# Two-layer linear-attention and token-mix block with top-1 expert routing

A Trainium2 kernel in raw Bass, and a series of changes to it. Each change is traced through the code, then its result is given.

The kernel runs two layers over 32 token tiles in eight groups of four: layer 0 is a linear-attention part and layer 1 a token-mix part, each followed by routed experts. Each group's rows are normalised, routed by an argmax over the experts, and sent by indirect DMA from Pool into a sorted DRAM table. The experts then work through 39 slots of 128 sorted rows: SP loads `xs`, the DVE normalises, PE transposes and multiplies, ACT and the DVE apply the ReLU, and Pool scatters `ys` back to token order. The last groups of a layer are routed while the first slots run. Every engine has its own program, and counting semaphores such as `rs2`, `s_xsn`, `s_ye`, `s_ys` and `s_sct` order the shared SBUF buffers and PSUM banks.

## The inputs

The reference program's inputs, by name, type and shape:

~~~text
L0_attn_a_x: float32 [4, 1024, 128]
L0_attn_a_W_q: float32 [128, 64]
L0_attn_a_W_k: float32 [128, 64]
L0_attn_a_W_v: float32 [128, 64]
L0_attn_a_W_o: float32 [64, 128]
L0_attn_b_time_decay: float32 [128]
L0_attn_b_time_mix_k: float32 [128]
L0_attn_b_time_mix_v: float32 [128]
L0_attn_b_time_mix_r: float32 [128]
L0_attn_b_Wk: float32 [128, 128]
L0_attn_b_Wv: float32 [128, 128]
L0_attn_b_Wr: float32 [128, 128]
L0_attn_b_Wo: float32 [128, 128]
L0_ffn_router_W: float32 [128, 8]
L0_ffn_router_b: float32 [8]
L0_ffn_W1: float32 [8, 128, 512]
L0_ffn_b1: float32 [8, 512]
L0_ffn_W2: float32 [8, 512, 128]
L0_ffn_b2: float32 [8, 128]
~~~

## The kernel

This version passes the check below. Parts that the changes do not touch are left out, as marked.

~~~python
from contextlib import ExitStack
import concourse.bass as bass
from concourse import mybir
ALU = mybir.AluOpType
ACT = mybir.ActivationFunctionType
F32 = mybir.dt.float32
BF16 = mybir.dt.bfloat16
I32 = mybir.dt.int32
AX_X = mybir.AxisListType.X
P = 128
GT = 4
EPS = 1e-5
ROUND = 16582912.0
NB = 3
ND = 16
NW = 4
RW = 132
RSTD = P
MEAN = P + 1
GATE = P + 2
IDC = P + 3
NOWHERE = 65536
NORM_BATCHES = [[0], [1], [2, 3], [4, 5], [6, 7]]
MIX_NORM_BATCHES = [[0], [1], [2], [3], [4], [5], [6, 7]]
ROUTE_BATCHES = [[g] for g in range(8)]
STAGES = [(3, 9), (6, 12), (7, 18)]
CHOOSE_AT, COUNT_AT, PLACE_AT, TABLE_AT = 3, 5, 5, 7
TABLE_STEPS = (3, 1, 2)
ALL, WIDE = 9, 13
def after(eng, sem, n):
    if n > 0:
        eng.wait_ge(sem, n)
def batch_of(batches, g):
    return next(b for b, groups in enumerate(batches) if g in groups)
def batch_ending(batches, g):
    return next((b for b, groups in enumerate(batches) if groups[-1] == g), None)
def hybrid_block(nc, x, w_q, w_k, w_v, w_o, time_decay, mix_v, mix_r, rw_v, rw_r, rw_o,
                 router_w, router_b, w1b, w2, b2, out):
    B, T, D = x.shape
    H = w_q.shape[1]
    E, _, W1C = w1b.shape
    DF = w2.shape[1]
    assert D == P and 2 * H == P
    TOK = B * T
    NT = TOK // P
    NG = NT // GT
    assert T // P // GT == 2
    assert NORM_BATCHES[-1][-1] == ROUTE_BATCHES[-1][-1] == NG - 1
    C = DF // P
    ST = NT + E - 1
    GW = GT * P
    YC = P + 1 + E
    VC = H + E
    KC = VC + H
    LASTB = len(ROUTE_BATCHES) - 1
    LASTG = NG - 1
# ... lines 57 to 60 left out
    CAP = TOK + P
    CAPT = CAP // P
    SPARE = E - 1
    SR = E * CAP + SPARE * P
    x_tok = x.rearrange("b t d -> (b t) d")
    out_tok = out.rearrange("b t d -> (b t) d")
    sorted_rows = [nc.dram_tensor(f"sorted{l}", [SR, RW], F32).ap() for l in range(2)]
    sorted_tiles = [a.rearrange("(n p) w -> n p w", p=P) for a in sorted_rows]
    x_mid = nc.dram_tensor("x_mid", [TOK, D], F32).ap()
    x_src = [x_tok, x_mid]
    x_new = [x_mid, out_tok]
    with ExitStack() as ctx:
        def sb(name, shape, dt=F32):
            return ctx.enter_context(nc.sbuf_tensor(name, shape, dt))
        def sem(name):
            return ctx.enter_context(nc.semaphore(name))
        def psum(name, shape):
            return ctx.enter_context(nc.psum_tensor(name, shape, F32))
# ... lines 79 to 154 left out
        top = sb("top", [P, NT])
        oh = sb("oh", [P, NT, E], BF16)
        posb = [sb(f"posb{b}", [P, GT * len(groups) + 1, E]) for b, groups in enumerate(ROUTE_BATCHES)]
        pick = sb("pick", [P, NT, E])
        place = sb("place", [P, NT], I32)
        ntile = sb("ntile", [1, len(STAGES), 2, E])
        gone = sb("gone", [1, len(STAGES), E + 1])
# ... lines 162 to 164 left out
        cover = sb("cover", [1, len(STAGES), E + 1])
        taken = sb("taken", [1, len(STAGES), E])
        past = sb("past", [1, ST, E])
        prod = sb("prod", [1, ST, E])
        skip = sb("skip", [1, ST])
        ends = sb("ends", [1, E], I32)
        etab = sb("etab", [1, ST], I32)
        rtab = sb("rtab", [1, ST], I32)
        pad = sb("pad", [P, RW])
        pad16 = sb("pad16", [16, P // 16, RW])
        xs = [sb(f"xs{b}", [P, RW]) for b in range(ND)]
        xsn = [sb(f"xsn{b}", [P, D]) for b in range(NB)]
        xsT = [sb(f"xsT{b}", [P, P]) for b in range(NB)]
        w1all = sb("w1all", [P, E, W1C])
        w1s = [sb(f"w1s{b}", [P, W1C]) for b in range(NW)]
        hT = [sb(f"hT{b}", [P, C, P]) for b in range(NB)]
        ys = [sb(f"ys{b}", [P, D]) for b in range(ND)]
        s_const = sem("s_const")
        s_memset = sem("s_memset")
# ... lines 184 to 194 left out
        BOTH = "st1 rs1 xn xT xTe st2 ve2 rs2 lead oh pos posb place xnew lgs".split()
        AS = {n: sem(f"a_{n}") for n in BOTH + ("qkp vp rel v phi z zq kvT kv scores am upd state o oe y "
                                                "dmax rden lold lnew").split()}
        BS = {n: sem(f"b_{n}") for n in BOTH + "xnd scan mix sig vm x2T x2Te logits lnew".split()}
        s_le = [sem(f"s_le{l}") for l in range(2)]
        s_gate = [sem(f"s_gate{l}") for l in range(2)]
        s_route = [sem(f"s_route{l}") for l in range(2)]
        s_table = [sem(f"s_table{l}") for l in range(2)]
        s_etab = [sem(f"s_etab{l}") for l in range(2)]
        s_ends = [sem(f"s_ends{l}") for l in range(2)]
        s_gone = [sem(f"s_gone{l}") for l in range(2)]
        s_pad = sem("s_pad")
        s_spare = sem("s_spare")
        s_fill = [sem(f"s_fill{l}") for l in range(2)]
        s_sent = [[sem(f"s_sent{l}{s}") for s in range(len(STAGES))] for l in range(2)]
        s_xs = [sem(f"s_xs{b}") for b in range(ND)]
        s_w1all = sem("s_w1all")
        s_w1 = sem("s_w1")
        s_sct = [sem(f"s_sct{b}") for b in range(ND)]
        s_xsn = sem("s_xsn")
        s_xsT = sem("s_xsT")
        s_xsTe = sem("s_xsTe")
        s_hA = sem("s_hA")
        s_hD = sem("s_hD")
        s_rA = sem("s_rA")
        s_rD = sem("s_rD")
        s_pre = sem("s_pre")
        s_ye = sem("s_ye")
        s_ys = sem("s_ys")
        def stage_of_batch(b):
            return next(s for s, (last, _) in enumerate(STAGES) if b <= last)
        def stage_slots(s):
            first = sum(n for _, n in STAGES[:s])
            return range(first, first + STAGES[s][1])
        def stage_of_slot(i):
            return next(s for s in range(len(STAGES)) if i in stage_slots(s))
        def rows_of_stage(s):
            return GT * sum(len(groups) for b, groups in enumerate(ROUTE_BATCHES) if stage_of_batch(b) == s)
        def tiles(g):
            return slice(g * GT, (g + 1) * GT)
        def span(groups):
            return slice(groups[0] * GT, (groups[-1] + 1) * GT)
        def val(t):
            return rows[:, t, 0:D]
        def column(c, t):
            return rows[:, t, c:c + 1].rearrange("p t o -> p (t o)")
        def per_tile(a, n):
            return a.unsqueeze(2).to_broadcast([P, n, E])
        def dmas(l, i, nbuf):
            return 16 * (l * len(range(i % nbuf, ST, nbuf)) + i // nbuf + 1)
        def ring_total(l, b, nbuf):
            return 16 * l * len(range(b, ST, nbuf))
        def in_16(a):
            return a.rearrange("(p r) w -> p r w", p=16)
        def on_act(i):
            return C if i < ALL else C // 2 + 1 if i < WIDE else C // 2
        def shared(l, i):
            return l * (ST - ALL) + max(0, i + 1 - ALL)
        def entry(eng, name, table, i, last):
            r = eng.alloc_register(name)
            eng.reg_load(r, table[0:1, i:i + 1])
            return eng.snap(r, donate=True, min_val=0, max_val=last)
        def opens_stage(i):
            return i == stage_slots(stage_of_slot(i))[0]
        def x2_bank(g):
            return bank[1] if g == LASTG else bank[3]
        def fill_rows(eng, l, e):
            r = entry(eng, f"end_{l}_{e}", ends, e, E * CAP - P)
            eng.dma_start(in_16(sorted_rows[l][bass.ds(r, P), :]), pad16[:]).then_inc(s_fill[l], 16)
        block = ctx.enter_context(nc.Block())
        @block.sync
        def _(sp):
            def load_x(l, g):
                src = x_src[l].rearrange("(n p) d -> p n d", p=P)
                sp.dma_start(rows[:, tiles(g), 0:D], src[:, tiles(g), :]).then_inc(s_x_in[g], 16)
            def load_xs(l, i):
                after(sp, s_sct[i % ND], dmas(l, i, ND) - 16)
                r = entry(sp, f"tile_{l}_{i}", rtab, i, SR // P - 1)
                sp.dma_start(xs[i % ND][:], sorted_tiles[l][bass.ds(r, 1)].rearrange("o p w -> (o p) w")
                             ).then_inc(s_xs[i % ND], 16)
            for l in range(2):
                load_x(l, 0)
# ... lines 277 to 302 left out
                for s in range(len(STAGES)):
# ... lines 304 to 309 left out
                    sp.wait_ge(s_etab[l], 2 * (s + 1))
                    sp.wait_ge(s_sent[l][s], 16 * (rows_of_stage(s) + (l == 0 and s == 0)))
                    for i in stage_slots(s):
                        load_xs(l, i)
                for b in range(ND):
                    sp.wait_ge(s_sct[b], ring_total(l + 1, b, ND))
        @block.gpsimd
        def _(pool):
            nc.gpsimd.memset(neg_half[:], -0.5)
            nc.gpsimd.memset(ident[:], 0.0)
            nc.gpsimd.memset(center[:], -1.0 / P)
            nc.gpsimd.memset(ones_col[:], 1.0).then_inc(s_memset, 1)
            pool.wait_ge(s_memset, 1)
            nc.gpsimd.affine_select(out=ident[:], in_=ident[:], compare_op=ALU.not_equal, fill=1.0, base=0,
                                    pattern=[[-1, P]], channel_multiplier=1)
            nc.gpsimd.affine_select(out=center[:], in_=center[:], compare_op=ALU.not_equal, fill=1.0 - 1.0 / P,
                                    base=0, pattern=[[-1, P]], channel_multiplier=1).then_inc(s_const, 1)
            def late_constants():
                nc.gpsimd.memset(causal[:], 1.0)
                nc.gpsimd.memset(before[:], 1.0)
                nc.gpsimd.memset(ones_bf[:], 1.0)
                nc.gpsimd.memset(pad[:, 0:IDC], 0.0)
                nc.gpsimd.memset(pad[:, IDC:IDC + 1].bitcast(I32), NOWHERE)
                nc.gpsimd.memset(pad16[:, :, 0:IDC], 0.0)
                nc.gpsimd.memset(pad16[:, :, IDC:IDC + 1].bitcast(I32), NOWHERE).then_inc(s_pad, 1)
                pool.wait_ge(s_pad, 1)
                nc.gpsimd.affine_select(out=causal[:], in_=causal[:], compare_op=ALU.is_ge, fill=0.0, base=0,
                                        pattern=[[1, P]], channel_multiplier=-1)
                nc.gpsimd.affine_select(out=before[:], in_=before[:], compare_op=ALU.is_gt, fill=0.0, base=0,
                                        pattern=[[1, P]], channel_multiplier=-1)
                nc.gpsimd.iota(rev8[:], pattern=[[-1, E]], base=E, channel_multiplier=0,
                               allow_small_or_imprecise_dtypes=True)
                nc.gpsimd.iota(cap8[:], pattern=[[CAP, E]], base=0, channel_multiplier=0,
                               allow_small_or_imprecise_dtypes=True)
                nc.gpsimd.iota(capt8[:], pattern=[[CAPT, E]], base=0, channel_multiplier=0,
                               allow_small_or_imprecise_dtypes=True)
                for s, (_, slots) in enumerate(STAGES):
                    first = stage_slots(s)[0]
                    nc.gpsimd.iota(slot_i[:, first:first + slots], pattern=[[1, slots]], base=0,
                                   channel_multiplier=0, allow_small_or_imprecise_dtypes=True)
                nc.gpsimd.iota(column(IDC, slice(0, NT)).bitcast(I32), pattern=[[P, NT]], base=0,
                               channel_multiplier=1).then_inc(s_const, 1)
            def scales(S, b):
                groups = (MIX_NORM_BATCHES if S is BS else NORM_BATCHES)[b]
                t = span(groups)
                n = GT * len(groups)
                pool.wait_ge(S["st1"], 2 * (groups[-1] + 1))
                if S is BS:
                    nc.gpsimd.tensor_scalar(nmean1[:, t], mv1[:, t, 0], -1.0, None, ALU.mult)
                nc.gpsimd.tensor_scalar(veps1[:, t], mv1[:, t, 1], EPS, None, ALU.add).then_inc(S["rs1"], 1)
                pool.wait_ge(S["rs1"], 3 * b + 1)
                nc.gpsimd.tensor_tensor(rstd1[:, t], veps1[:, t], neg_half[:, 0:n], ALU.pow).then_inc(S["rs1"], 1)
                pool.wait_ge(S["rs1"], 3 * b + 2)
                if S is AS:
                    nc.gpsimd.tensor_tensor(std1[:, t], veps1[:, t], rstd1[:, t], ALU.mult).then_inc(S["rs1"], 1)
                else:
                    nc.gpsimd.tensor_tensor(nmr1[:, t], nmean1[:, t], rstd1[:, t], ALU.mult).then_inc(S["rs1"], 1)
            def row_scales(S, b):
                groups = ROUTE_BATCHES[b]
                t = span(groups)
                n = GT * len(groups)
                pool.wait_ge(S["ve2"], b + 1)
                nc.gpsimd.tensor_tensor(column(RSTD, t), veps2[:, t], neg_half[:, 0:n], ALU.pow).then_inc(S["rs2"], 1)
            def z_dot_q(g):
                p = g % 2
                pool.wait_ge(AS["z"], g + 1)
                pool.wait_ge(AS["phi"], g + 1)
                after(pool, AS["y"], g - 1)
                nc.gpsimd.tensor_tensor(op[p][0:H, :], zT[p][:], qk[p][0:H, :], ALU.mult).then_inc(AS["zq"], 1)
            def old_logits(g):
                pool.wait_ge(AS["kv"], g + 1)
                pool.wait_ge(AS["rs1"], 3 * (batch_of(NORM_BATCHES, g) + 1))
                nc.gpsimd.tensor_tensor(lold[:, tiles(g)], kv[g % 2][:, :, H:VC], per_tile(std1[:, tiles(g)], GT),
                                        ALU.mult).then_inc(AS["lold"], 1)
            def rows_ready(l, S, g):
                b = batch_of(ROUTE_BATCHES, g)
                pool.wait_ge(S["xnew"], g + 1)
                pool.wait_ge(S["rs2"], b + 1)
                pool.wait_ge(s_gate[l], 2 * (b + 1))
                pool.wait_ge(S["place"], b + 1)
            def send_tile(l, t):
                b = batch_of(ROUTE_BATCHES, t // GT)
                pool.indirect_dma_start(sorted_rows[l], bass.IndirectOffsetOnAxis(ap=place[:, t:t + 1], axis=0),
                                        rows[:, t, :], None).then_inc(s_sent[l][stage_of_batch(b)], 16)
            def send(l, S, g, half=None):
                if half != 1:
                    rows_ready(l, S, g)
                for t in range(g * GT + (GT // 2 if half == 1 else 0), (g + 1) * GT - (GT // 2 if half == 0 else 0)):
                    send_tile(l, t)
            def scatter(l, i):
                b = i % ND
                pool.wait_ge(s_ys, l * ST + i + 1)
                pool.indirect_dma_start(x_new[l], bass.IndirectOffsetOnAxis(ap=xs[b][:, IDC:IDC + 1].bitcast(I32),
                                                                            axis=0),
                                        ys[b][:], None, bounds_check=last_token, oob_is_err=False
                                        ).then_inc(s_sct[b], 16)
            def experts(l):
                row_scales((AS, BS)[l], LASTB)
                for i in range(ST):
                    scatter(l, i)
                    if i == PLACE_AT:
                        for g in ROUTE_BATCHES[LASTB]:
                            send(l, (AS, BS)[l], g)
            def first_indirect():
                pool.indirect_dma_start(x_new[0], bass.IndirectOffsetOnAxis(ap=pad[:, IDC:IDC + 1].bitcast(I32), axis=0),
                                        pad[:, 0:P], None, bounds_check=last_token, oob_is_err=False
                                        ).then_inc(s_sent[0][0], 16)
            r_last = pool.alloc_register("last_token")
            pool.reg_mov(r_last, TOK - 1)
            last_token = pool.snap(r_last, min_val=0, max_val=TOK - 1)
            scales(AS, 0)
            scales(AS, 1)
            late_constants()
            for b in range(2, len(NORM_BATCHES) - 1):
                scales(AS, b)
            first_indirect()
            for k in range(NG + 1):
                if k == 2:
                    scales(AS, len(NORM_BATCHES) - 1)
                after(pool, AS["oh"], k - 2)
                if 0 <= k - 1 < NG:
                    z_dot_q(k - 1)
                if k == NG:
                    send(0, AS, k - 4, 1)
                if k - 2 >= 0:
                    old_logits(k - 2)
                    row_scales(AS, k - 2)
                if 4 <= k < NG:
                    send(0, AS, k - 4, 1)
                if k - 3 >= 0:
                    send(0, AS, k - 3, 0)
            send(0, AS, LASTG - 2, 1)
            old_logits(LASTG)
            send(0, AS, LASTG - 1)
            experts(0)
            for b in range(5):
                scales(BS, b)
            for k in range(NG + 1):
                if 0 <= k - 1 < LASTB:
                    row_scales(BS, k - 1)
                if k == 1:
                    scales(BS, 5)
                if k == 3:
                    scales(BS, 6)
                if k - 2 >= 0:
                    send(1, BS, k - 2)
            experts(1)
        @block.scalar
        def _(act):
            act.dma_start(wraw[:, 0:H], w_q).then_inc(s_wattn, 16)
            act.dma_start(wraw[:, H:2 * H], w_k).then_inc(s_wattn, 16)
            act.dma_start(wraw[:, 2 * H:3 * H], w_v).then_inc(s_wattn, 16)
            act.dma_start(wraw[:, 3 * H:3 * H + E], router_w).then_inc(s_wattn, 16)
            def fetch_table(function):
                act.wait_ge(s_memset, 1)
                nc.scalar.activation(unread[:], neg_half[:], function)
            def norm(S, g):
                p = g % 2
                b = batch_of(MIX_NORM_BATCHES if S is BS else NORM_BATCHES, g)
                act.wait_ge(S["rs1"], 3 * b + (2 if S is AS else 3))
                after(act, S["xT"], g - 1)
                for j in range(GT // 2 if S is BS and g == 0 else GT):
                    t = g * GT + j
                    if S is AS:
# ... lines 474 to 478 left out
            def evac_xT(S, g, read):
                act.wait_ge(S["xT"], g + 1)
                after(act, S[read], g - 1)
                nc.scalar.copy(xnT[g % 2][:], bank[0][:]).then_inc(S["xTe"], 1)
            def lexp(l, S, b):
                t = span(ROUTE_BATCHES[b])
                act.wait_ge(S["lead"], b + 1)
                nc.scalar.activation(le[:, t], ld[:, t], ACT.Exp).then_inc(s_le[l], 1)
            def row_veps(S, b):
                t = span(ROUTE_BATCHES[b])
                act.wait_ge(S["st2"], 2 * (ROUTE_BATCHES[b][-1] + 1))
                nc.scalar.activation(veps2[:, t], column(GATE, t), ACT.Copy, bias=EPS).then_inc(S["ve2"], 1)
            def phi_parts(g):
# ... lines 492 to 495 left out
            def evac_v(g):
                act.wait_ge(AS["vp"], g + 1)
                after(act, AS["kvT"], g - 1)
                nc.scalar.copy(vT[g % 2][:], bank[2][0:VC, :]).then_inc(AS["v"], 1)
# ... lines 500 to 506 left out
            def evac_o(g):
                act.wait_ge(AS["o"], g + 1)
                after(act, AS["y"], g - 1)
                nc.scalar.copy(op[g % 2][H:P, :], bank[5][H:P, :]).then_inc(AS["oe"], 1)
            def turned_weights():
                act.wait_ge(s_wc_pe, 2)
                nc.scalar.copy(woT[:], bank[3][:, 0:H]).then_inc(s_wc_act, 1)
            def router_weights():
                act.wait_ge(s_wc_pe, 3)
                nc.scalar.copy(wox[H:P, D + 1:YC], bank[3][H:P, H:H + E]).then_inc(s_wc_act, 1)
# ... lines 517 to 558 left out
            def evac_x2T(g):
                act.wait_ge(BS["x2T"], g + 1)
                after(act, BS["logits"], g - 1)
                nc.scalar.copy(x2T[g % 2][:], x2_bank(g)[:]).then_inc(BS["x2Te"], 1)
# ... lines 563 to 586 left out
            def experts(l):
                def evac_xs(i):
                    act.wait_ge(s_xsT, l * ST + i + 1)
                    nc.scalar.copy(xsT[i % NB][:], bank[0][:, 0:P]).then_inc(s_xsTe, 1)
                def relu(i):
                    act.wait_ge(s_hA, l * ST + i + 1)
                    for c in range(on_act(i)):
                        last = nc.scalar.activation(hT[i % NB][:, c], bank[2 + i % 2][:, c * P:(c + 1) * P], ACT.Relu,
                                                    bias=w1s[i % NW][:, DF + c:DF + c + 1])
                    last.then_inc(s_rA, 1)
                evac_xs(0)
                if l == 0:
                    copy_w1(0, 1)
                evac_xs(1)
                relu(0)
                if l == 1:
                    evac_x2T(LASTG)
                copy_w1(l, 2)
                for i in range(ST):
                    if i + 2 < ST:
                        evac_xs(i + 2)
                    if i + 1 < ST:
                        relu(i + 1)
                    if i == 0:
                        lexp(l, (AS, BS)[l], LASTB - 1)
                    if i == 1:
                        row_veps((AS, BS)[l], LASTB)
                    if i == CHOOSE_AT + 1:
                        lexp(l, (AS, BS)[l], LASTB)
                    if i + 3 < ST:
                        copy_w1(l, i + 3)
            fetch_table(ACT.Exp)
            norm(AS, 0)
            act.wait_ge(s_wc_pe, 1)
            nc.scalar.copy(wc[:], bank[1][:, 0:3 * H + E]).then_inc(s_wc_act, 1)
# ... lines 622 to 638 left out
        def _(dve):
            def moments(S, w, g):
                done = S[("st1", "st2")[w - 1]]
                stats = (stats1, stats2)[w - 1]
                for t in range(g * GT, (g + 1) * GT):
                    last = nc.vector.bn_stats(stats[:, t], val(t))
                last.then_inc(done, 1)
                dve.wait_ge(done, 2 * g + 1)
                for t in range(g * GT, (g + 1) * GT):
                    to = mv1[:, t] if w == 1 else rows[:, t, MEAN:MEAN + 2]
                    last = nc.vector.bn_aggr(to, stats[:, t])
                last.then_inc(done, 1)
            def first_moments(l, g):
                dve.wait_ge(s_x_in[g], 16 * (l + 1))
                moments((AS, BS)[l], 1, g)
            def choose(l, S, b, half=None):
                t = span(ROUTE_BATCHES[b])
                n = GT * len(ROUTE_BATCHES[b])
# ... lines 657 to 667 left out
            def logits_of(l, S, b, t, n, step):
                dve.wait_ge(S["rs2"], b + 1)
                if l == 0:
                    dve.wait_ge(AS["lold"], ROUTE_BATCHES[b][-1] + 1)
                    step(nc.vector.tensor_tensor(lsum[:, t], lnew[:, t], lold[:, t], ALU.add))
                    sums = lsum[:, t]
# ... lines 674 to 676 left out
                else:
                    dve.wait_ge(S["logits"], ROUTE_BATCHES[b][-1] + 1)
                    sums = bank[6][:, 0:n * E].rearrange("p (j e) -> p j e", e=E)
                nc.vector.tensor_tensor(ls[:, t], sums, per_tile(column(RSTD, t), n), ALU.mult
# ... lines 681 to 685 left out
            def argmax_of(S, b, t, n, rev, step):
# ... lines 687 to 692 left out
                nc.vector.tensor_tensor(oh[:, t], rev, per_tile(top[:, t], n), ALU.is_equal).then_inc(S["oh"], 1)
            def placed(l, S, b):
                t = span(ROUTE_BATCHES[b])
                n = GT * len(ROUTE_BATCHES[b])
                counts = bank[1] if b >= LASTB - 1 else (attn_counts, bank[7])[l]
                dve.wait_ge(S["pos"], b + 1)
                so_far = cap8[:] if b == 0 else posb[b - 1][:, GT * len(ROUTE_BATCHES[b - 1])]
                nc.vector.tensor_tensor(posb[b][:], counts[:, 0:(n + 1) * E].rearrange("p (j e) -> p j e", e=E),
                                        so_far.unsqueeze(1).to_broadcast([P, n + 1, E]), ALU.add
                                        ).then_inc(S["posb"], 1)
                dve.wait_ge(S["posb"], 2 * b + 1)
                nc.vector.tensor_tensor(pick[:, t], posb[b][:, 0:n], oh[:, t], ALU.mult).then_inc(S["posb"], 1)
                dve.wait_ge(s_le[l], b + 1)
                nc.vector.tensor_reduce(sm[:, t], le[:, t], AX_X, ALU.add).then_inc(s_gate[l], 1)
                dve.wait_ge(S["posb"], 2 * b + 2)
                with nc.allow_low_precision(reason="whole numbers below 2**24"):
                    nc.vector.tensor_reduce(place[:, t], pick[:, t], AX_X, ALU.add).then_inc(S["place"], 1)
                dve.wait_ge(s_gate[l], 2 * b + 1)
                nc.vector.reciprocal(column(GATE, t), sm[:, t]).then_inc(s_gate[l], 1)
                if b == LASTB:
                    nc.vector.tensor_copy(ends[:], posb[b][0:1, n]).then_inc(s_ends[l], 1)
            outs = pair6[:, :, 0:2 * YC].rearrange("p b (j c) -> p b j c", c=YC)
            def by_bank(a):
                return a.rearrange("p (b j) -> p b j", b=2)
# ... lines 717 to 723 left out
            def add_attention(g):
# ... lines 725 to 729 left out
                for j in range(GT):
                    v = val(g * GT + j)
                    last = nc.vector.scalar_tensor_tensor(out=v, in0=outs[:, j // 2, j % 2, 0:D],
                                                          scalar=rden[:, g * GT + j:g * GT + j + 1], in1=v,
                                                          op0=ALU.mult, op1=ALU.add)
                last.then_inc(AS["xnew"], 1)
            def mask_scores(g):
                dve.wait_ge(AS["scores"], g + 1)
# ... lines 738 to 763 left out
            def attn_slot(k):
# ... lines 765 to 772 left out
                if 0 <= k - 2:
                    dve.wait_ge(AS["xnew"], k - 1)
                    moments(AS, 2, k - 2)
                if 0 <= k - 1 < LASTG:
# ... lines 777 to 809 left out
            def add_mix(g):
# ... lines 811 to 818 left out
                v = rows[:, tiles(g), 0:D]
                nc.vector.tensor_tensor(v, v, tm[:], ALU.add).then_inc(BS["xnew"], 1)
            def mix_slot(k):
                if 0 <= k - 1:
# ... lines 823 to 827 left out
                if 0 <= k - 1:
                    dve.wait_ge(BS["xnew"], k)
                    moments(BS, 2, k - 1)
                if k + 1 < NG:
# ... lines 832 to 841 left out
                if k == LASTG - 1:
                    slot_table(1, 0, (0, 1, 2))
            def keep_logits():
                dve.wait_ge(BS["logits"], NG)
                nc.vector.tensor_copy(lnew[:, tiles(LASTG)], bank[5][:, 0:GT * E].rearrange("p (j e) -> p j e", e=E)
                                      ).then_inc(BS["lnew"], 1)
            def whole_tiles():
                half = (P - 1) / 2 / P
                for i in range(2):
                    nc.vector.tensor_scalar(whole8[:, i], capt8[:], -1.0, (-half, half)[i], ALU.mult, ALU.add)
            def slot_table(l, s, parts):
# ... lines 853 to 861 left out
                def per_slot(a):
                    return a.unsqueeze(1).to_broadcast([1, count, E])
# ... lines 864 to 874 left out
                if 1 in parts:
# ... lines 876 to 881 left out
                    with nc.allow_low_precision(reason="whole numbers below 2**24"):
                        nc.vector.tensor_reduce(etab[:, i], past[:, i, 0:E - 1], AX_X, ALU.add).then_inc(s_etab[l], 1)
                if 2 in parts:
                    step(nc.vector.tensor_tensor(prod[:, i], past[:, i], per_slot(jump[:, s]), ALU.mult))
# ... lines 886 to 908 left out
                    src = (bank[6][:, 0:P], bank[7][:, P:2 * P])[w]
                    share = (0.5, 1.0)[w]
                    nc.vector.tensor_scalar(wx[:, w], src, vec[:, 1 + w:2 + w], share, ALU.mult, ALU.mult)
                    last = nc.vector.tensor_scalar(wp[:, w], src, mix_c[:, w:w + 1], share, ALU.mult, ALU.mult)
                last.then_inc(s_setup_dve, 1)
            def experts(l):
                def norm_rows(i):
                    b = i % ND
                    dve.wait_ge(s_xs[b], dmas(l, i, ND))
                    if i == NB:
                        dve.wait_ge(s_xsT, l * ST + 1)
                    nc.vector.tensor_scalar(xsn[i % NB][:], xs[b][:, 0:D], xs[b][:, MEAN:MEAN + 1],
                                            xs[b][:, RSTD:RSTD + 1], ALU.subtract, ALU.mult).then_inc(s_xsn, 1)
                def hidden(i):
                    b = i % ND
                    e = entry(dve, f"b2_{l}_{i}", etab, i, E - 1)
                    if i == 0:
                        dve.wait_ge(s_xsn, l * ST + 1)
                    else:
                        dve.wait_ge(s_pre, l * ST + i)
                    nc.vector.scalar_tensor_tensor(out=xs[b][:, 0:D],
                                                   in0=b2b[:, bass.ds(e, 1), :].rearrange("p o d -> p (o d)"),
                                                   scalar=xs[b][:, GATE:GATE + 1], in1=xs[b][:, 0:D],
                                                   op0=ALU.mult, op1=ALU.add).then_inc(s_pre, 1)
                    if on_act(i) == C:
                        return
                    dve.wait_ge(s_hD, shared(l, i))
                    for c in range(on_act(i), C):
                        f = (c - on_act(i)) * P
                        last = nc.vector.tensor_scalar(hT[i % NB][:, c], bank[4 + i % 2][:, f:f + P],
                                                       w1s[i % NW][:, DF + c:DF + c + 1], 0.0, ALU.add,
                                                       ALU.max)
                    last.then_inc(s_rD, 1)
                def add_y(i):
                    b = i % ND
                    dve.wait_ge(s_ye, l * ST + i + 1)
                    if i == ST - 1:
                        dve.wait_ge(s_pre, l * ST + i + 1)
                    nc.vector.scalar_tensor_tensor(out=ys[b][:], in0=bank[6 + i % 2][:, 0:P],
                                                   scalar=xs[b][:, GATE:GATE + 1], in1=xs[b][:, 0:D],
                                                   op0=ALU.mult, op1=ALU.add).then_inc(s_ys, 1)
                S = (AS, BS)[l]
                final = len(STAGES) - 1
                dve.wait_ge(s_w2, 16 * (1 + E))
                if l == 0:
                    denominators(LASTG)
                    add_attention(LASTG)
                    norm_rows(0)
                else:
                    norm_rows(0)
                    add_mix(LASTG)
                norm_rows(1)
                hidden(0)
                norm_rows(2)
                choose(l, S, LASTB - 1)
                for i in range(ST):
                    if i + 3 < ST:
                        norm_rows(i + 3)
                    if i + 1 < ST:
                        hidden(i + 1)
                    add_y(i)
                    if i == 0:
                        if l == 1:
                            keep_logits()
                        placed(l, S, LASTB - 1)
                        dve.wait_ge(S["xnew"], NG)
                        moments(S, 2, LASTG)
                    if i == 1:
                        slot_table(l, 0, (3,))
                        slot_table(l, 1, (0,))
                    if i == 2:
                        slot_table(l, 1, (1, 2))
                    if i == TABLE_AT - 1:
                        slot_table(l, 1, (3,))
                    if i == CHOOSE_AT:
                        choose(l, S, LASTB, 0)
                    if i == CHOOSE_AT + 1:
                        choose(l, S, LASTB, 1)
                    if i == PLACE_AT:
                        placed(l, S, LASTB)
                    if TABLE_AT <= i < TABLE_AT + 3:
                        slot_table(l, final, (i - TABLE_AT,))
# ... lines 991 to 1015 left out
        def _(pe):
            def weights():
                pe.wait_ge(s_const, 1)
                pe.wait_ge(s_wattn, 16 * 4)
                nc.tensor.matmul(bank[1][:, 0:3 * H + E], center[:], wraw[:], start=True, stop=True
                                 ).then_inc(s_wc_pe, 1)
            def turn_output_weights():
                pe.wait_ge(s_wo, 16 * 3)
                nc.tensor.transpose(bank[3][:, 0:H], wo_lo[:], ident[0:H, 0:H]).then_inc(s_wc_pe, 1)
            def router_weights():
                pe.wait_ge(s_wc_act, 2)
                nc.tensor.matmul(bank[3][H:P, H:H + E], woT[:], wc[:, 3 * H:3 * H + E], start=True, stop=True
                                 ).then_inc(s_wc_pe, 1)
            def transpose_x(S, g):
# ... lines 1030 to 1035 left out
                last.then_inc(S["xT"], 1)
            def count(S, b, to):
                t = span(ROUTE_BATCHES[b])
                n = GT * len(ROUTE_BATCHES[b])
                pe.wait_ge(S["oh"], b + 1)
                after(pe, S["posb"], 2 * b - 1)
                nc.tensor.matmul(to[:, 0:n * E], before[:], oh[:, t].rearrange("p j e -> p (j e)"), start=True,
                                 stop=False, skip_group_check=True)
                for j in range(n):
                    o = oh[:, t.start + j:t.start + j + 1].to_broadcast([P, n - j, E])
                    last = nc.tensor.matmul(to[:, E * (j + 1):E * (n + 1)].rearrange("p (i e) -> p i e", e=E),
                                            ones_bf[:], o, start=False, stop=(j == n - 1), skip_group_check=True)
                last.then_inc(S["pos"], 1)
# ... lines 1049 to 1056 left out
            def project_v(g):
                after(pe, AS["v"], g)
                nc.tensor.matmul(bank[2][0:VC, :], wc[:, 2 * H:3 * H + E], xnT[g % 2][:], start=True, stop=True
                                 ).then_inc(AS["vp"], 1)
# ... lines 1061 to 1125 left out
            def warm_up(n):
                pe.wait_ge(s_const, 1)
                for _ in range(n):
                    nc.tensor.matmul(bank[4][:, 0:P], ident[:], ident[:], start=True, stop=True)
            def keep_clock(n):
                for _ in range(n):
                    nc.tensor.matmul(bank[0][:], ident[:], w2s[:, 0].rearrange("f c d -> f (c d)"), start=True, stop=True)
            def attn_slot(k):
# ... lines 1134 to 1151 left out
                if 3 <= k < NG:
                    pe.wait_ge(AS["xnew"], k - 1)
                    count(AS, k - 3, attn_counts)
                if 0 <= k - 1:
# ... lines 1156 to 1158 left out
                if k == NG:
                    pe.wait_ge(AS["xnew"], k - 1)
                    count(AS, k - 3, attn_counts)
                if k < NG:
                    project_v(k)
            def mix_to(g, j):
                return mix_pair[g % 2][:, j // 2, 2 * P * (j % 2):2 * P * (j % 2 + 1)]
# ... lines 1166 to 1180 left out
            def transpose_x2(g):
                pe.wait_ge(BS["xnew"], g + 1)
                after(pe, BS["x2Te"], g)
                for j in range(GT):
                    last = nc.tensor.transpose(x2_bank(g)[:, j * P:(j + 1) * P], val(g * GT + j), ident[:])
                last.then_inc(BS["x2T"], 1)
            def logits(g):
                pe.wait_ge(BS["x2Te"], g + 1)
                to = bank[5] if g == LASTG else bank[6]
                if g < LASTG:
                    after(pe, BS["lgs"], g)
                for j in range(GT):
                    last = nc.tensor.matmul(to[:, E * j:E * (j + 1)],
                                            x2T[g % 2][:, j * P:(j + 1) * P], wc[:, 3 * H:3 * H + E],
                                            start=True, stop=True)
                last.then_inc(BS["logits"], 1)
            def mix_slot(k):
                if k == 0:
# ... lines 1199 to 1208 left out
                if 2 <= k < LASTG:
                    count(BS, k - 2, bank[7])
                if 0 <= k - 1:
                    transpose_x2(k - 1)
                mix_scan(k, 1)
                if k == LASTG:
                    count(BS, k - 2, bank[7])
            def setup_transposes():
                pe.wait_ge(s_wmix, 16 * 6)
                nc.tensor.transpose(bank[7][:, 0:P], rwo[:], ident[:])
                nc.tensor.transpose(bank[7][:, P:2 * P], rwr[:], ident[:]).then_inc(s_setup_pe, 1)
            def setup_product():
                pe.wait_ge(s_setup_dve, 1)
                nc.tensor.matmul(bank[6][:, 0:P], rwv[:], rwoT[:], start=True, stop=True).then_inc(s_setup_pe, 1)
            def experts(l):
                S = (AS, BS)[l]
                def turn(i):
                    pe.wait_ge(s_xsn, l * ST + i + 1)
                    nc.tensor.transpose(bank[0][:, 0:P], xsn[i % NB][:], ident[:]).then_inc(s_xsT, 1)
                def first(i):
                    pe.wait_ge(s_xsTe, l * ST + i + 1)
                    for half, ready in ((0, s_hA), (1, s_hD)):
                        if half == 1 and on_act(i) == C:
                            continue
                        first_c, n = ((0, on_act(i)), (on_act(i), C - on_act(i)))[half]
                        for c in range(n):
                            f = (first_c + c) * P
                            mm = nc.tensor.matmul(bank[2 + 2 * half + i % 2][:, c * P:(c + 1) * P],
                                                  w1s[i % NW][:, f:f + P], xsT[i % NB][:], start=True, stop=True)
                        mm.then_inc(ready, 1)
                def second(i):
                    if opens_stage(i):
                        pe.wait_ge(s_etab[l], 2 * stage_of_slot(i) + 1)
                    after(pe, s_ys, l * ST + i - 1)
                    e = entry(pe, f"w2_{l}_{i}", etab, i, E - 1)
                    pe.wait_ge(s_rA, l * ST + i + 1)
                    for c in range(C):
                        if c == on_act(i):
                            pe.wait_ge(s_rD, shared(l, i))
                        mm = nc.tensor.matmul(bank[6 + i % 2][:, 0:P], hT[i % NB][:, c],
                                              w2s[:, bass.ds(e, 1), c, :].rearrange("p o d -> p (o d)"),
                                              start=(c == 0), stop=(c == C - 1))
                    mm.then_inc(s_ye, 1)
                if l == 0:
                    project_out(LASTG)
                    keep_clock(3)
                turn(0)
                if l == 0:
                    pe.wait_ge(AS["v"], NG)
                    first(0)
                else:
                    pe.wait_ge(BS["vm"], LASTG)
                    first(0)
                turn(1)
                if l == 1:
                    transpose_x2(LASTG)
                for i in range(ST):
                    if i + 1 < ST:
                        if l == 1 and i + 1 == 3:
                            pe.wait_ge(BS["lnew"], 1)
                        first(i + 1)
                    if i + 2 < ST:
                        turn(i + 2)
                    if i == COUNT_AT:
                        count(S, LASTB, bank[1])
                    if i == 0:
                        if l == 0:
                            pe.wait_ge(AS["xnew"], NG)
                            pe.wait_ge(AS["lnew"], NG)
                        else:
                            pe.wait_ge(BS["lgs"], LASTB)
                    second(i)
                    if i == 0:
                        if l == 1:
                            logits(LASTG)
                        count(S, LASTB - 1, bank[1])
            warm_up(12)
            weights()
            warm_up(5)
            transpose_x(AS, 0)
            warm_up(3)
            for k in range(NG + 1):
                attn_slot(k)
                if k == 0:
# ... lines 1293 to 1305 left out
_INS = ['L0_attn_a_x', 'L0_attn_a_W_q', 'L0_attn_a_W_k', 'L0_attn_a_W_v', 'L0_attn_a_W_o',
# ... lines 1307 to 1309 left out
def kernel(**inputs):
# ... lines 1311 to 1319 left out
    for name in _INS:
        a = _np.ascontiguousarray(inputs[name])
        arrays[f"in_{name}"] = a
        args.append(nc.dram_tensor(f"in_{name}", a.shape, _mybir.dt.from_np(a.dtype), kind="ExternalInput").ap())
    out = nc.dram_tensor("out", inputs['L0_attn_a_x'].shape, _mybir.dt.float32, kind="ExternalOutput").ap()
# ... lines 1325 to 1328 left out
~~~

## The check

Each version is built for the chip and then run in the instruction-level simulator with its race detector on. The run must end, and the outputs must be finite and agree with the reference within bounds. A version can fail by a data race (a PSUM bank conflict among them), a semaphore race, a deadlock, NaN or inf, wrong values, a read of memory that it has not written, or a refusal by the build. The simulator fills memory that was never written with NaN and refuses most reads of bytes that still belong to an earlier tile.

## Change 1, to the kernel above

~~~diff
--- before.py
+++ after.py
@@ -1,3 +1,4 @@
+import itertools
 from contextlib import ExitStack
 import concourse.bass as bass
 from concourse import mybir
@@ -26,6 +27,7 @@
 STAGES = [(3, 9), (6, 12), (7, 18)]
 CHOOSE_AT, COUNT_AT, PLACE_AT, TABLE_AT = 3, 5, 5, 7
 TABLE_STEPS = (3, 1, 2)
+PAUSE = 320
 ALL, WIDE = 9, 13
 def after(eng, sem, n):
     if n > 0:
@@ -171,6 +173,7 @@
         etab = sb("etab", [1, ST], I32)
         rtab = sb("rtab", [1, ST], I32)
         pad = sb("pad", [P, RW])
+        idle_row = sb("idle_row", [1, PAUSE])
         pad16 = sb("pad16", [16, P // 16, RW])
         xs = [sb(f"xs{b}", [P, RW]) for b in range(ND)]
         xsn = [sb(f"xsn{b}", [P, D]) for b in range(NB)]
@@ -204,6 +207,7 @@
         s_ends = [sem(f"s_ends{l}") for l in range(2)]
         s_gone = [sem(f"s_gone{l}") for l in range(2)]
         s_pad = sem("s_pad")
+        s_pause = sem("s_pause")
         s_spare = sem("s_spare")
         s_fill = [sem(f"s_fill{l}") for l in range(2)]
         s_sent = [[sem(f"s_sent{l}{s}") for s in range(len(STAGES))] for l in range(2)]
@@ -403,13 +407,19 @@
                                                                             axis=0),
                                         ys[b][:], None, bounds_check=last_token, oob_is_err=False
                                         ).then_inc(s_sct[b], 16)
+            def pause(n):
+                after(pool, s_pause, n)
+                nc.gpsimd.memset(idle_row[:], 0.0).then_inc(s_pause, 1)
             def experts(l):
-                row_scales((AS, BS)[l], LASTB)
+                pauses = itertools.count(l * (ST + GT))
                 for i in range(ST):
+                    pause(next(pauses))
                     scatter(l, i)
                     if i == PLACE_AT:
-                        for g in ROUTE_BATCHES[LASTB]:
-                            send(l, (AS, BS)[l], g)
+                        rows_ready(l, (AS, BS)[l], LASTG)
+                        for t in range(LASTG * GT, NT):
+                            pause(next(pauses))
+                            send_tile(l, t)
             def first_indirect():
                 pool.indirect_dma_start(x_new[0], bass.IndirectOffsetOnAxis(ap=pad[:, IDC:IDC + 1].bitcast(I32), axis=0),
                                         pad[:, 0:P], None, bounds_check=last_token, oob_is_err=False
@@ -451,7 +461,11 @@
                     scales(BS, 5)
                 if k == 3:
                     scales(BS, 6)
-                if k - 2 >= 0:
+                if k == NG:
+                    send(1, BS, k - 2, 0)
+                    row_scales(BS, LASTB)
+                    send(1, BS, k - 2, 1)
+                elif k - 2 >= 0:
                     send(1, BS, k - 2)
             experts(1)
         @block.scalar
@@ -609,7 +623,7 @@
                         relu(i + 1)
                     if i == 0:
                         lexp(l, (AS, BS)[l], LASTB - 1)
-                    if i == 1:
+                    if i == l:
                         row_veps((AS, BS)[l], LASTB)
                     if i == CHOOSE_AT + 1:
                         lexp(l, (AS, BS)[l], LASTB)
@@ -966,10 +980,13 @@
                         norm_rows(i + 3)
                     if i + 1 < ST:
                         hidden(i + 1)
+                    if i == 0 and l == 0:
+                        dve.wait_ge(S["xnew"], NG)
+                        moments(S, 2, LASTG)
+                        placed(l, S, LASTB - 1)
                     add_y(i)
-                    if i == 0:
-                        if l == 1:
-                            keep_logits()
+                    if i == 0 and l == 1:
+                        keep_logits()
                         placed(l, S, LASTB - 1)
                         dve.wait_ge(S["xnew"], NG)
                         moments(S, 2, LASTG)
@@ -1277,10 +1294,11 @@
                             pe.wait_ge(AS["lnew"], NG)
                         else:
                             pe.wait_ge(BS["lgs"], LASTB)
+                    if i == 0 and l == 0:
+                        count(S, LASTB - 1, bank[1])
                     second(i)
-                    if i == 0:
-                        if l == 1:
-                            logits(LASTG)
+                    if i == 0 and l == 1:
+                        logits(LASTG)
                         count(S, LASTB - 1, bank[1])
             warm_up(12)
             weights()
~~~

Pool memsets paced by s_pause precede each scatter and last-group send, row_scales leaves experts and is called in layer 1's send loop, and layer 0's first-slot count, moments and placed move earlier. Two things are to be checked: whether rs2 reaches LASTB + 1 in both AS and BS, and whether each s_pause wait equals the memsets already issued.

For `AS`, the loop calls `row_scales(AS, k - 2)` for k from 2 to 8: batches 0 to 6, seven increments of `rs2`. The call in `experts` is gone and `send(0, AS, LASTG - 1)` stays whole. For `BS`, `row_scales(BS, k - 1)` gives batches 0 to 6 and the branch `k == NG` gives batch 7, so that count reaches 8. `AS["rs2"]` ends at 7.

Each `pause` adds one to `s_pause`. `experts(0)` makes 39 + 4 = 43 of them, counting from 0, and `experts(1)` counts from 43, so every wait equals the memsets already issued. This place holds.

At `i == CHOOSE_AT`, slot 3, the DVE has run `add_y(3)` and enters `choose(l, S, LASTB, 0)`, where `logits_of` waits for `rs2` 8. No write of batch 7 is left to raise it. `s_ys` stands at 4, so Pool stops in `scatter(0, 4)`, which wants 5 from `add_y(4)`, behind the `choose`. PE's `turn(7)` wants `norm_rows(7)`, also behind it, and ACT's last `lexp` waits for `lead` 8, for which batch 7 must first be chosen. The kernel deadlocks.

Verdict: it deadlocks.

Result: the version deadlocked.

~~~text
DeadlockException: Deadlock detected!
simulate(): machine quiescent with 8 timeline(s) still parked — deadlock:
  Core 0: DVE is stuck at I-3667 (EventSemaphore, just before kernel.py:686): a_rs2 (Sem127) is 7 and must be >= 8. Everything found on this core that adds to it has run; PL I-1000 (TensorTensor, kernel.py:376) is the last in program order.
  Core 0: SP is stuck at I-231 (TensorLoad, kernel.py:259): s_sct4 (Sem226) is 0 and must be >= 16. PL I-1054 (DMACopy, kernel.py:406) would add 16, but PL is stuck at it; 5 more instructions would add to it.
  Core 0: PE is stuck at I-6091 (Matmult, kernel.py:1244): s_xsn (Sem238) is 7 and must be >= 8. DVE I-3677 (TensorScalarPtr, kernel.py:934) would add 1, but comes 6 instructions after I-3667, where DVE is stuck; 70 more instructions would add to it.
[cut]
~~~

## Change 2, to the kernel above

~~~diff
--- before.py
+++ after.py
@@ -942,8 +942,8 @@
                 def add_y(i):
                     b = i % ND
                     dve.wait_ge(s_ye, l * ST + i + 1)
-                    if i == ST - 1:
-                        dve.wait_ge(s_pre, l * ST + i + 1)
+                    dve.wait_ge(s_pre, l * ST + i + 1)
+                    after(dve, s_sct[b], dmas(l, i, ND) - 16)
                     nc.vector.scalar_tensor_tensor(out=ys[b][:], in0=bank[6 + i % 2][:, 0:P],
                                                    scalar=xs[b][:, GATE:GATE + 1], in1=xs[b][:, 0:D],
                                                    op0=ALU.mult, op1=ALU.add).then_inc(s_ys, 1)
@@ -1224,6 +1224,7 @@
                 S = (AS, BS)[l]
                 def turn(i):
                     pe.wait_ge(s_xsn, l * ST + i + 1)
+                    after(pe, s_xsTe, l * ST + i)
                     nc.tensor.transpose(bank[0][:, 0:P], xsn[i % NB][:], ident[:]).then_inc(s_xsT, 1)
                 def first(i):
                     pe.wait_ge(s_xsTe, l * ST + i + 1)
~~~

add_y now waits on s_pre in every slot and on s_sct for its ring buffer, and turn waits on s_xsTe for the preceding slot. Two things are to be checked: whether the s_sct count add_y(i) awaits is reached by scatters that do not depend on that add_y, and whether evac_xs(i - 1) can raise s_xsTe without PE work placed after turn(i).

`add_y(i)` awaits `dmas(l, i, ND) - 16` on `s_sct[b]`: 16 for each earlier slot of buffer `b` over both layers, and none for slots 0 to 15 of layer 0. SP's `load_xs(l, i)` awaits that very count before its load, and the DVE's `norm_rows(i)`, which stands ahead of `add_y(i)`, awaits that load through `s_xs`. The DVE has therefore already passed the needed scatters, and none of them depends on this `add_y`. The `s_pre` wait asks for `l * ST + i + 1`. `hidden(i + 1)`, also ahead of `add_y(i)`, asks for the same number, and the last slot already had the wait.

`turn(i)` now awaits `l * ST + i` on `s_xsTe`. For i of 1 and more, `first(i - 1)` stands before it on PE and waits for exactly that value, so `evac_xs(i - 1)` has finished without any PE work placed after `turn(i)`. For `turn(0)` the count is 0 in layer 0, where `after` emits nothing. In layer 1 it is 39, which `first(38)` of layer 0 awaited. None of the added waits can park an engine, and the orders stay.

Verdict: it passes the check.

Result: the version passed the check.

## Change 3, to the kernel above

~~~diff
--- before.py
+++ after.py
@@ -1,3 +1,4 @@
+import itertools
 from contextlib import ExitStack
 import concourse.bass as bass
 from concourse import mybir
@@ -26,6 +27,7 @@
 STAGES = [(3, 9), (6, 12), (7, 18)]
 CHOOSE_AT, COUNT_AT, PLACE_AT, TABLE_AT = 3, 5, 5, 7
 TABLE_STEPS = (3, 1, 2)
+PAUSE = 320
 ALL, WIDE = 9, 13
 def after(eng, sem, n):
     if n > 0:
@@ -171,6 +173,7 @@
         etab = sb("etab", [1, ST], I32)
         rtab = sb("rtab", [1, ST], I32)
         pad = sb("pad", [P, RW])
+        idle_row = sb("idle_row", [1, PAUSE])
         pad16 = sb("pad16", [16, P // 16, RW])
         xs = [sb(f"xs{b}", [P, RW]) for b in range(ND)]
         xsn = [sb(f"xsn{b}", [P, D]) for b in range(NB)]
@@ -204,6 +207,7 @@
         s_ends = [sem(f"s_ends{l}") for l in range(2)]
         s_gone = [sem(f"s_gone{l}") for l in range(2)]
         s_pad = sem("s_pad")
+        s_pause = sem("s_pause")
         s_spare = sem("s_spare")
         s_fill = [sem(f"s_fill{l}") for l in range(2)]
         s_sent = [[sem(f"s_sent{l}{s}") for s in range(len(STAGES))] for l in range(2)]
@@ -404,7 +408,6 @@
                                         ys[b][:], None, bounds_check=last_token, oob_is_err=False
                                         ).then_inc(s_sct[b], 16)
             def experts(l):
-                row_scales((AS, BS)[l], LASTB)
                 for i in range(ST):
                     scatter(l, i)
                     if i == PLACE_AT:
@@ -440,7 +443,9 @@
                     send(0, AS, k - 3, 0)
             send(0, AS, LASTG - 2, 1)
             old_logits(LASTG)
-            send(0, AS, LASTG - 1)
+            send(0, AS, LASTG - 1, 0)
+            row_scales(AS, LASTB)
+            send(0, AS, LASTG - 1, 1)
             experts(0)
             for b in range(5):
                 scales(BS, b)
@@ -451,7 +456,11 @@
                     scales(BS, 5)
                 if k == 3:
                     scales(BS, 6)
-                if k - 2 >= 0:
+                if k == NG:
+                    send(1, BS, k - 2, 0)
+                    row_scales(BS, LASTB)
+                    send(1, BS, k - 2, 1)
+                elif k - 2 >= 0:
                     send(1, BS, k - 2)
             experts(1)
         @block.scalar
@@ -609,7 +618,7 @@
                         relu(i + 1)
                     if i == 0:
                         lexp(l, (AS, BS)[l], LASTB - 1)
-                    if i == 1:
+                    if i == l:
                         row_veps((AS, BS)[l], LASTB)
                     if i == CHOOSE_AT + 1:
                         lexp(l, (AS, BS)[l], LASTB)
@@ -966,10 +975,13 @@
                         norm_rows(i + 3)
                     if i + 1 < ST:
                         hidden(i + 1)
+                    if i == 0 and l == 0:
+                        dve.wait_ge(S["xnew"], NG)
+                        moments(S, 2, LASTG)
+                        placed(l, S, LASTB - 1)
                     add_y(i)
-                    if i == 0:
-                        if l == 1:
-                            keep_logits()
+                    if i == 0 and l == 1:
+                        keep_logits()
                         placed(l, S, LASTB - 1)
                         dve.wait_ge(S["xnew"], NG)
                         moments(S, 2, LASTG)
@@ -1277,10 +1289,11 @@
                             pe.wait_ge(AS["lnew"], NG)
                         else:
                             pe.wait_ge(BS["lgs"], LASTB)
+                    if i == 0 and l == 0:
+                        count(S, LASTB - 1, bank[1])
                     second(i)
-                    if i == 0:
-                        if l == 1:
-                            logits(LASTG)
+                    if i == 0 and l == 1:
+                        logits(LASTG)
                         count(S, LASTB - 1, bank[1])
             warm_up(12)
             weights()
~~~

row_scales for LASTB moves from experts to between two half sends of group LASTG - 1 in both layers, layer 0's first-slot count, moments, placed and row_veps move earlier, and unused pause declarations are added. Two things are to be checked: whether the ve2 wait there is met without later Pool work, and whether layer 0's earlier count finds bank[1]'s previous accesses finished.

In layer 0, `ve2` reaches 8 in `row_veps` at ACT's `i == 0`, after `st2` reaches 16 in `moments(S, 2, LASTG)`, now ahead of `placed` and `add_y(0)`. The first half send awaits that `placed`, which needs `s_le` 7 from the `lexp` ahead of `row_veps`, and `pos` 7 from the count ahead of `second(0)`. In layer 1, `moments` runs in slot 0 and `row_veps` in slot 1. All this uses slots 0 to 3 of stage 0, whose groups 0 to 3 Pool has sent. Each `rs2` gets one increment per batch, eight in all.

Layer 0's count moves above `second(0)` alone. That function's `s_rA` wait covered `relu(0)`, which reads `bank[2]`; its `s_etab` wait covered a table that `hidden(0)` loads before `choose(l, S, LASTB - 1)`. The count still follows `s_xsTe` 2, from `evac_xs(1)` directly before `relu(0)` on ACT, and `oh` 7, from that `choose`. Only `relu(0)` drops out of the order, and it does not touch `bank[1]`. The next count there awaits `posb` 13, raised by `placed`'s read.

Verdict: it passes the check.

Result: the version passed the check.
